# A change to a kernel

A Trainium2 kernel in raw Bass for eight cores. Each change is traced through the code before it is run; then its result is given, and at the end why.

## The inputs

From the reference program:

~~~python
kernel_name = 'mk_seq_preln_d1_jaxref_1024_e77b6c'
~~~

The reference program's inputs, by name, type and shape, before any split over the cores:

~~~text
L0_attn_x: float32 [8, 4096, 1024]
L0_attn_norm_weight: float32 [1024]
L0_attn_w_qkv: float32 [384, 1024]
L0_attn_temperature: float32 [8, 1, 1]
L0_attn_w_out: float32 [1024, 128]
L0_ffn_W_Q: float32 [1024, 1024]
L0_ffn_W_K: float32 [1024, 1024]
L0_ffn_W_O: float32 [1024, 1024]
L0_ffn_W_inv: float32 [1024, 1024]
L0_ffn_V_fwd: float32 [8, 1024, 64]
L0_ffn_W_fwd: float32 [8, 1024, 64]
L0_ffn_U_fwd: float32 [8, 1024, 64]
L0_ffn_b_fwd: float32 [8, 1024]
L0_ffn_V_inv: float32 [8, 1024, 64]
L0_ffn_W_inv_exp: float32 [8, 1024, 64]
L0_ffn_U_inv: float32 [8, 1024, 64]
L0_ffn_b_inv: float32 [8, 1024]
L0_ffn_router_w1: float32 [1024, 1024]
L0_ffn_router_b1: float32 [1024]
L0_ffn_router_w2: float32 [8, 1024]
L0_ffn_router_b2: float32 [8]
L0_ffn_alpha_bi: float32 []
L0_ffn_expert_bias: float32 [8]
~~~

## The kernel

This version passes the check below. Parts that the changes do not touch are left out, as marked.

~~~python
import numpy as np
import concourse.bass as bass
import concourse.mybir as mybir
from concourse.bass_utils import run_bass_kernel_spmd
F32 = mybir.dt.float32
BF16 = mybir.dt.bfloat16
AF = mybir.ActivationFunctionType
ALU = mybir.AluOpType
AX = mybir.AxisListType
D = 1024
T = 4096
NCH = 8
HEADS = 8
KEXP = 8
KR = 512
TILE = 512
NT = T // TILE
EPS_LN = 1e-5
EPS_RMS = 1e-6
def _pack_cm(m):
    r, c = m.shape
    return np.ascontiguousarray(
        m.reshape(r // 128, 128, c).transpose(1, 0, 2).reshape(128, -1))
def _pack_halves(m):
    p = _pack_cm(m).reshape(128, NCH, 2, 512)
    return np.ascontiguousarray(p.transpose(0, 2, 1, 3).reshape(128, -1))
def _tiles(xb):
    return np.ascontiguousarray(
        xb.reshape(NT, TILE, NCH, 128).transpose(0, 3, 2, 1).reshape(NT * 128, NCH * TILE))
def _host_prep(inp):
# ... lines 31 to 58 left out
    for name, key in (("r2b", "router_b2"), ("eb", "expert_bias")):
        col = np.zeros((128, 1), dtype=np.float32)
        col.reshape(4, 32)[:, 0:16] = np.tile(g["L0_ffn_" + key].reshape(8), 2)
# ... lines 62 to 66 left out
    al[:, 8:16] = alpha
    w["alpha16"] = al.reshape(128, 1)
    w["ident"] = np.eye(128, dtype=np.float32)
    mask = np.full((128, 128), -30000.0, dtype=np.float32)
    for h in range(HEADS):
        mask[16 * h:16 * h + 16, 16 * h:16 * h + 16] = 0.0
    w["mask"] = mask
    token = 128 * np.arange(4)[:, None, None] + 32 * np.arange(4)[None, None, :] + np.arange(32)[None, :, None]
    nv = 1.0 / (TILE * np.arange(NT)[None, None, :, None] + token[:, :, None, :] + 1.0)
    w["nvinv"] = np.repeat(nv.reshape(128, NT * 4, 1), 2, axis=2).reshape(128, -1).astype(np.float32)
    return xs, w
FOLD = {"UO": 0, "hF": 16, "M": 32, "vF": 48, "hI": 56, "vI": 72, "C": 80, "BF": 88, "BI": 96, "end": 104}
def _pieces():
    order = []
    for t in range(NT):
        order += [("x", t, 0), ("x", t, 1)]
    for q in (0, 2):
        order += [("U", q), ("U", q + 1), ("WOT", q), ("WOT", q + 1)]
    order += [("R1T", q) for q in range(2)]
    order += [("WQ", q) for q in range(4)]
    order += [("R1T", q) for q in range(2, 4)]
    return {p: i for i, p in enumerate(order)}
PIECE = _pieces()
def rch(ap_, c, w=TILE):
    return ap_[:, c * w:(c + 1) * w]
PROJ_AT = [(), (0,), (1, 2), (), (3,), (4, 5), (6, 7), ()]
def _vorder():
    order = []
    for s in range(NT):
        for k in range(NCH):
            if s + 1 < NT:
                order += [(s + 1, "proj", p) for p in PROJ_AT[k]]
        if s >= 1:
            order += [(s - 1, "out", k) for k in range(NCH)]
        for k in range(NCH):
            order += [(s, "yw", k), (s, "xv", k)]
    order += [(NT - 1, "out", k) for k in range(4)]
    return {g: i for i, g in enumerate(order)}
VSLOT = _vorder()
SQ_ALL = 3
END_BANKS = (0, 1, 2, 7)
def vslot(s, what, k):
    return VSLOT[(s, what, k)]
def build_program():
    nc = bass.Bass("TRN2", target_bir_lowering=False)
    dx = nc.dram_tensor("xT", [NT * 128, NCH * TILE], F32, kind="ExternalInput").ap()
    dout = nc.dram_tensor("outT", [NT * 128, NCH * TILE], F32, kind="ExternalOutput").ap()
    dwts = nc.dram_tensor("wts_by_expert", [NT, 32, TILE], BF16).ap()
    dw = {}
    for name, shape in [
        ("wqkvT", [128, NCH * 384]), ("woutT", [128, 1024]),
        ("WQ", [128, NCH * D]), ("WK", [128, NCH * D]), ("WIN", [128, NCH * D]),
        ("WINT", [128, NCH * D]), ("R1T", [128, NCH * D]), ("WOT", [128, NCH * D]),
        ("U", [128, NCH * D]), ("bT", [128, NCH * 32]), ("R2", [128, 2 * NCH * 32]),
        ("Vf", [128, NCH * KR]), ("Wf", [128, NCH * KR]),
        ("Vix", [128, NCH * KR]), ("Wiy", [128, NCH * KR]),
        ("gamma", [128, 8]), ("r1b", [128, 8]), ("temp", [128, 1]),
        ("r2b", [128, 1]), ("eb", [128, 1]), ("alpha", [128, 1]), ("alpha16", [128, 1]),
        ("ident", [128, 128]), ("mask", [128, 128]), ("nvinv", [128, NT * 8]),
    ]:
        dw[name] = nc.dram_tensor(name, shape, F32, kind="ExternalInput").ap()
    def sb(name, shape, dtype):
        return nc.alloc_sbuf_tensor(name, shape, dtype).ap()
    AhF = sb("AhF", [128, NCH * D], BF16)
    AhI = sb("AhI", [128, NCH * D], BF16)
    AvFI = sb("AvFI", [128, 2 * NCH * KR], BF16)
    AvF, AvI = AvFI[:, 0:NCH * KR], AvFI[:, NCH * KR:2 * NCH * KR]
    R1Tb = nc.alloc_sbuf_tensor("R1Tb", [128, NCH * D], BF16)
    Bfi = R1Tb.ap()
    R1Tb = R1Tb.ap()
    BF, BI = Bfi[:, 0:NCH * KR], Bfi[:, NCH * KR:2 * NCH * KR]
    UO = sb("UO", [128, NCH * D], BF16)
# ... lines 139 to 143 left out
    m2b = sb("m2b", [128, TILE], F32)
    varb = sb("varb", [128, TILE], F32)
    ssb0 = sb("ssb0", [128, TILE], F32)
# ... lines 147 to 149 left out
    nvinvS = sb("nvinvS", [128, NT * 8], F32)
    negid = sb("negid", [128, 128], BF16)
    invd = sb("invd", [128, 128], BF16)
# ... lines 153 to 156 left out
    epsB = sb("epsB", [128, 1], F32)
    maskS = sb("maskS", [128, 128], F32)
# ... lines 159 to 163 left out
    r2bS = sb("r2bS", [128, 1], F32)
    ebS = sb("ebS", [128, 1], F32)
    bias2 = sb("bias2", [128, 1], F32)
    alphaS = sb("alphaS", [128, 1], F32)
    alpha16 = sb("alpha16S", [128, 1], F32)
    nqk = sb("nqk", [128, 2 * NT], F32)
    sqn = sb("sqn", [128, 2], F32)
    rqk = sb("rqk", [128, 2], F32)
    sclq = sb("sclq", [128, 1], F32)
    smx1 = sb("smx1", [128, 1], F32)
    smx2 = sb("smx2", [128, 1], F32)
    carry = sb("carry", [128, NCH], F32)
    smxM = sb("smxM", [128, 8], F32)
    sumM = sb("sumM", [128, 8], F32)
    smxQ = sb("smxQ", [128, 8], F32)
    wts = sb("wts", [128, 128], BF16)
    wtsT = sb("wtsT", [128, 128], BF16)
    lgsb = sb("lgsb", [128, 128], F32)
    lgT = sb("lgT", [128, 128], F32)
    SBUF_TOP = 229344
    base = (nc._sbuf_addr_for_side("left") + 31) // 32 * 32
    KB = 1024
    def at(name, shape, dtype, off):
        size = int(np.prod(shape[1:])) * mybir.dt.size(dtype)
        assert base + off + size <= SBUF_TOP, (name, base + off + size - SBUF_TOP)
        return nc.alloc_sbuf_tensor_at(name, shape, dtype, offset=base + off).ap()
# ... lines 190 to 213 left out
    Ab = at("Ab", [128, 128], BF16, 53 * KB)
    ybuf = [at("ybuf0", [128, NCH * TILE], F32, 64 * KB),
            at("ybuf1", [128, NCH * TILE], F32, 0),
            at("ybuf2", [128, NCH * TILE], F32, 16 * KB)]
    cumS = at("cumS", [128, NCH * TILE], F32, 32 * KB)
    P2 = at("P2", [128, NCH * TILE], BF16, 48 * KB)
    yn = [at("yn0", [128, NCH * TILE], BF16, 88 * KB), at("yn1", [128, NCH * TILE], BF16, 56 * KB)]
    hsb = [at(f"hsb{i}", [128, TILE], BF16, (80 + i if i < 6 else 94 + i) * KB) for i in range(8)]
    accM = at("accM", [128, TILE], F32, 86 * KB)
    hiM = at("hiM", [128, TILE], BF16, 96 * KB)
    loM = at("loM", [128, TILE], BF16, 97 * KB)
    hiS = at("hiS", [128, TILE], BF16, 98 * KB)
    loS = at("loS", [128, TILE], BF16, 99 * KB)
    bank = [nc.alloc_psum_tensor(f"pb{i}", [128, 512], F32).ap() for i in range(8)]
    bank16 = [x.bitcast(BF16) for x in bank]
    names = (
        "ld_wqkv0", "ld_wqkv1", "ld_gamma", "ld_temp", "ld_mask", "ld_identf", "ld_r1b", "ld_r2b", "ld_eb",
        "ld_alpha", "ld_alpha16", "ld_nvinv", "ld_identb", "ld_wout", "ld_R2", "ld_bT",
        "ld_WINT", "ld_Vf", "ld_Vix", "ld_WIN", "ld_Wiy",
        "ld_WK", "ld_Wf", "st_in0", "st_in1", "st_in2", "st_in3", "st_in4", "st_in5", "st_cast", "y_in0", "y_in1", "y_in2", "out_st",
        "consts", "wq_gv", "wq_ga", "wq_mean", "wq_c", "a_msq", "a_sq", "a_sqv", "a_m2", "a_var", "a_ln", "a_s",
        "a_qkv", "a_ev", "a_tr", "a_trs", "a_gram", "a_nsq",
        "eth", "n_sum", "n_sqrt", "n_max", "n_rec", "n_scl", "t_rk", "rk_row", "t_col", "colsb",
        "s_scale", "s_mask", "s_max", "s_exp", "s_sum", "s_rec", "s_A", "t_wat", "wat",
        "t_bO", "bO", "bias2", "fold_mm", "fold_a", "fold_v", "proj0", "res0",
        "sq", "sumM", "sumS", "hiM", "hiS", "splitM", "splitS", "negm", "msq", "negm_sb", "m2",
        "var", "ln", "rstd", "cen", "norm", "h_mm", "gelu", "lg_mm", "lg_ev", "lt", "smax", "ssub", "sexp",
        "ssum", "srec", "snv", "wprod", "wts", "w_out", "wfm", "w_in", "wmul", "e_mm", "e_ev", "v_mm", "v_ev", "carry",
    )
    S = {n: nc.alloc_semaphore(n) for n in names}
    def tensor_program(e):
        def cast(*piece):
            e.wait_ge(S["st_cast"], PIECE[piece] + 1)
        def a_stats(t, h):
            b = t % 2
            if t >= 2 and h == 0:
# ... lines 250 to 260 left out
        def a_qkv(t, oc, h):
            g = 3 * t + oc
            cast("x", t, h)
            if g >= 4 and h == 0:
                e.wait_ge(S["a_ev"], g - 3)
            for c in range(4 * h, 4 * h + 4):
                if g == 0:
                    e.wait_ge(S["wq_c"], c + 1)
                i = e.matmul(bank[2 + g % 4], wqc[:, c * 384 + oc * 128:c * 384 + (oc + 1) * 128],
                             rch(x16[t % 3], c), start=(c == 0), stop=(c == NCH - 1))
            if h == 1:
                i.then_inc(S["a_qkv"], 1)
        def a_transpose(t):
            e.wait_ge(S["a_ev"], 3 * t + 2)
            if t >= 1:
                e.wait_ge(S["a_trs"], t)
            for k in range(4):
                e.transpose(bank16[6][:, k * 256:k * 256 + 128],
                            qk[t % 2][:, k * 128:(k + 1) * 128], identb)
                i = e.transpose(bank16[6][:, k * 256 + 128:k * 256 + 256],
                                qk[t % 2][:, TILE + k * 128:TILE + (k + 1) * 128], identb)
            i.then_inc(S["a_tr"], 1)
        def a_gram(t):
            e.wait_ge(S["a_trs"], t + 1)
            for k in range(4):
                i = e.matmul(bank[7][:, 0:128], trs[t % 2][:, k * 256:k * 256 + 128],
                             trs[t % 2][:, k * 256 + 128:k * 256 + 256],
                             start=(t == 0 and k == 0), stop=(t == NT - 1 and k == 3))
            i.then_inc(S["a_gram"], 1)
        e.wait_ge(S["consts"], 1)
        for c in range(NCH):
            e.wait_ge(S["wq_gv" if c < 6 else "wq_ga"], c % 6 + 1)
            i = e.matmul(bank[7][:, 0:384], invd, wqc[:, c * 384:(c + 1) * 384], start=(c == 0),
                         stop=(c == NCH - 1))
# ... lines 295 to 306 left out
        a_stats(1, 1)
        e.wait_ge(S["ld_identb"], 16)
        for t in range(1, NT):
            if t >= 2:
# ... lines 311 to 321 left out
        def fold_group(g, lhs, lw, lo, rhs, rw, ro):
            if g >= 4:
                e.wait_ge(S["fold_a" if g % 2 == 0 else "fold_v"], (g - 4) // 2 + 1)
            for c in range(NCH):
                i = e.matmul(bank[g % 4], lhs[:, c * lw + lo:c * lw + lo + 128],
                             rhs[:, c * rw + ro:c * rw + ro + 512] if rw < D else
                             rhs.rearrange("p (q c n) -> p q c n", q=4, c=NCH)[:, ro // 256:ro // 256 + 2, c, :],
                             start=(c == 0), stop=(c == NCH - 1))
            i.then_inc(S["fold_mm"], 1)
        def fold_wide(name, k0, k1, lhs, rhs):
            for k in range(k0, k1):
                if name == "M":
                    fold_group(FOLD[name] + k, lhs, D, (k % 8) * 128, rhs, D, (k // 8) * 512)
                elif name == "hF":
                    if k in (0, 2, 4, 6):
                        cast("WQ", k // 2)
                    fold_group(FOLD[name] + k, lhs, 256, (k % 8) // 2 * 2048 + (k % 2) * 128, rhs, 512,
                               (k // 8) * 4096)
                elif name == "UO":
                    fold_group(FOLD[name] + k, lhs, 512, (k % 8) // 4 * 4096 + (k % 4) * 128,
                               rhs, 512, (k // 8) * 4096)
                else:
                    fold_group(FOLD[name] + k, lhs, D, (k % 8) * 128, rhs, 512, (k // 8) * 4096)
        def fold_narrow(name, lhs, rhs):
            for k in range(NCH):
                if name == "vF":
                    fold_group(FOLD[name] + k, lhs, 256, k // 2 * 2048 + (k % 2) * 128, rhs, KR, 0)
                else:
                    fold_group(FOLD[name] + k, lhs, D, k * 128, rhs, KR, 0)
        def mean(s):
            e.wait_ge(S["splitM"], s + 1)
            if s >= 1:
                e.wait_ge(S["var"], s)
            e.matmul(bank[7], negid, hiM, start=True, stop=False)
            e.matmul(bank[7], negid, loM, start=False, stop=True).then_inc(S["negm"], 1)
        def squares(s):
            e.wait_ge(S["splitS"], s + 1)
            e.wait_ge(S["negm_sb"], s + 1)
            e.matmul(bank[7], invd, hiS, start=True, stop=False)
            e.matmul(bank[7], invd, loS, start=False, stop=True).then_inc(S["msq"], 1)
        e.wait_ge(S["a_var"], NT)
        cast("WOT", 1)
        fold_wide("UO", 0, 1, Ub, WOTb)
        a_gram(NT - 1)
        fold_wide("UO", 1, 4, Ub, WOTb)
        cast("U", 3)
        fold_wide("UO", 4, 6, Ub, WOTb)
        e.wait_ge(S["n_rec"], 1)
        e.wait_ge(S["ld_identf"], 16)
# ... lines 371 to 375 left out
        e.wait_ge(S["rk_row"], 1)
        e.matmul(bank[5][:, 0:128], ones1F, rkrow, start=True, stop=True).then_inc(S["t_col"], 1)
        fold_wide("UO", 10, 16, Ub, WOTb)
        e.wait_ge(S["ld_bT"], 16)
        e.wait_ge(S["colsb"], 1)
        for half in range(2):
# ... lines 382 to 389 left out
        e.wait_ge(S["s_A"], 1)
        e.wait_ge(S["ld_wout"], 16)
        for half in range(2):
            e.matmul(bank[6 + half], Ab, woutb[:, half * 512:(half + 1) * 512], start=True,
                     stop=True).then_inc(S["t_wat"], 1)
        fold_wide("hF", 2, 6, WQb, R1Tb)
        e.wait_ge(S["wat"], 2)
        e.wait_ge(S["bO"], 1)
        for oc in range(NCH):
            if oc >= 2:
                e.wait_ge(S["res0"], oc - 1)
            e.matmul(bank[4 + oc % 2], WATb[:, oc * 128:(oc + 1) * 128], vfm[:, 0:TILE], start=True,
                     stop=True).then_inc(S["proj0"], 1)
            if oc == 2:
                cast("R1T", 3)
            fold_wide("hF", 6 + oc, 7 + oc, WQb, R1Tb)
        fold_wide("hF", 14, 16, WQb, R1Tb)
        e.wait_ge(S["ld_WINT"], 16)
        fold_wide("M", 0, 16, WINTb, WQb)
        mean(0)
        e.wait_ge(S["ld_Vf"], 16)
        fold_narrow("vF", WQb, Vfb)
        squares(0)
        e.wait_ge(S["fold_a"], FOLD["vF"] // 2)
        e.wait_ge(S["fold_v"], FOLD["vF"] // 2)
        fold_wide("hI", 0, 16, Mb, R1Tb)
        e.wait_ge(S["ld_Vix"], 16)
        fold_narrow("vI", Mb, Vixb)
        e.wait_ge(S["ld_WIN"], 16)
        e.wait_ge(S["ld_Wiy"], 16)
        fold_narrow("C", WINb, Wiyb)
        e.wait_ge(S["ld_WK"], 16)
        e.wait_ge(S["ld_Wf"], 16)
        fold_narrow("BF", WKb, Wfb)
        e.wait_ge(S["fold_a"], FOLD["BF"] // 2)
        e.wait_ge(S["fold_v"], FOLD["BF"] // 2)
        fold_narrow("BI", WKb, Cb)
        def v_bank(g):
            if g >= 4:
                e.wait_ge(S["v_ev"], g - 3)
            return 3 + g % 4
        def h_group(s, br, jc):
            n = 16 * s + (8 if br else 0) + jc
            if n >= 2:
                e.wait_ge(S["gelu"], n - 1)
            w = AhI if br else AhF
            for c in range(NCH):
                i = e.matmul(bank[n % 2], w[:, c * D + jc * 128:c * D + (jc + 1) * 128],
                             rch(yn[s % 2], c), start=(c == 0), stop=(c == NCH - 1))
            i.then_inc(S["h_mm"], 1)
        def logits(s, b):
            e.wait_ge(S["gelu"], 16 * s + 4 * b + 4)
            if b == 0 and s >= 1:
                e.wait_ge(S["lg_ev"], s)
            for k in range(4 * b, 4 * b + 4):
                for j in range(4):
                    i = e.matmul(bank[2][32 * j:32 * j + 32, 0:128], rch(R2b, k, 32), rch(hsb[k % 8], j, 128),
                                 start=(k == 0), stop=(k == 15), tile_position=(0, 32 * j))
            i.then_inc(S["lg_mm"], 1)
        def proj(s, oc):
            k = v_bank(vslot(s, "proj", oc))
            e.matmul(bank[k], WATb[:, oc * 128:(oc + 1) * 128], vfm[:, s * TILE:(s + 1) * TILE],
                     start=True, stop=True).then_inc(S["v_mm"], 1)
        def branch_mm(s, what, kc):
            k = v_bank(vslot(s, what, kc))
            wide = (BF, BI) if what == "yw" else (AvF, AvI)
            w = wide[kc // 4]
            for c in range(NCH):
                i = e.matmul(bank[k], w[:, c * KR + (kc % 4) * 128:c * KR + (kc % 4 + 1) * 128],
                             rch(yn[s % 2], c), start=(c == 0), stop=(c == NCH - 1))
            i.then_inc(S["v_mm"], 1)
        def end_out(dst, dc, k0, k1, start, stop):
            for kc in range(k0, k1):
                if dc == 0:
                    e.wait_ge(S["wmul"], NCH * (NT - 1) + kc + 1)
                i = e.matmul(dst, UO[:, kc * D + dc * 128:kc * D + (dc + 1) * 128], rch(P2, kc),
                             start=(start and kc == k0), stop=(stop and kc == k1 - 1))
            return i
        def end_bias(dst, dc, start, stop):
            j = dc % 4
            return e.matmul(dst, bO[32 * j:32 * j + 32, (dc // 4) * 128:(dc // 4 + 1) * 128],
                            wfm[32 * j:32 * j + 32, :], start=start, stop=stop, tile_position=(32 * j, 0))
        def out_group(s, dc):
            k = v_bank(vslot(s, "out", dc))
            for kc in range(NCH):
                if dc == 0:
                    e.wait_ge(S["wmul"], NCH * s + kc + 1)
                e.matmul(bank[k], UO[:, kc * D + dc * 128:kc * D + (dc + 1) * 128], rch(P2, kc),
                         start=(kc == 0), stop=False)
        def out_bias(s, i):
            e.wait_ge(S["wfm"], 16 * (s + 1))
            for j in range(4):
                k = 3 + vslot(s, "out", 4 * i + j) % 4
                e.matmul(bank[k], bO[32 * j:32 * j + 32, i * 128:(i + 1) * 128], wfm[32 * j:32 * j + 32, :],
                         start=False, stop=True, tile_position=(32 * j, 0)).then_inc(S["v_mm"], 1)
        e.wait_ge(S["ld_R2"], 16)
        for s in range(NT):
            more, last = s + 1 < NT, s + 1 == NT
            e.wait_ge(S["norm"], NCH * (s + 1))
            for jc in range(NCH):
                if s == 0 and jc < 2:
                    e.wait_ge(S["fold_a" if jc == 0 else "fold_v"], FOLD["end"] // 2 - 1)
                h_group(s, 0, jc)
                if s == 0 and jc == 1:
                    e.wait_ge(S["fold_a"], FOLD["end"] // 2)
                    e.wait_ge(S["fold_v"], FOLD["end"] // 2)
                if more:
                    for k in PROJ_AT[jc]:
                        proj(s + 1, k)
            for half in range(2):
# ... lines 500 to 502 left out
                    out_bias(s - 1, half)
                    for b in ((0, 1), (2,))[half]:
                        logits(s, b)
                for jc in range(4 * half, 4 * half + 4):
                    h_group(s, 1, jc)
                    if s == 0 and jc % 4 == 0:
                        for b in ((0, 1), (2,))[half]:
                            logits(s, b)
                    if more and jc == 3:
                        mean(s + 1)
                    if more and jc == 5:
                        squares(s + 1)
            for kc in range(NCH):
                branch_mm(s, "yw", kc)
                if kc == 0:
                    logits(s, 3)
                branch_mm(s, "xv", kc)
        e.wait_ge(S["lg_ev"], NT)
        e.wait_ge(S["gelu"], 16 * NT)
        e.wait_ge(S["var"], NT)
        for dc in range(4):
            end_out(bank[v_bank(vslot(NT - 1, "out", dc))], dc, 0, 4, True, False)
# ... lines 525 to 527 left out
        for dc in range(4):
            end_bias(bank[3 + vslot(NT - 1, "out", dc) % 4], dc, False, True).then_inc(S["v_mm"], 1)
        for dc in range(4, 8):
            end_bias(bank[END_BANKS[dc % 4]], dc, True, False)
        for dc in range(4, 8):
            end_out(bank[END_BANKS[dc % 4]], dc, 0, 8, False, True).then_inc(S["e_mm"], 1)
    def vector_program(e):
        for ap_, val in ((negid, -1.0 / 1024.0), (invd, 1.0 / 1024.0), (ones1F, 1.0), (onesCol, 1.0),
# ... lines 536 to 538 left out
        def a_sq_tail(t):
            part = slice(5 * TILE, NCH * TILE)
            e.wait_ge(S["st_cast"], PIECE[("x", t, 1)] + 1)
            e.wait_ge(S["a_msq"], 2 * t)
            e.tensor_mul(xsq[:, part], x16[t % 3][:, part], x16[t % 3][:, part]).then_inc(S["a_sqv"], 1)
# ... lines 544 to 555 left out
        def a_var(t):
            e.wait_ge(S["a_msq"], 2 * t + 2)
            e.wait_ge(S["a_m2"], t + 1)
            if t >= 1:
                e.wait_ge(S["a_ln"], t)
            e.tensor_sub(varb[64:128, :], bank[t % 2][64:128, :], m2b[64:128, :]).then_inc(S["a_var"], 1)
        def a_qkv(t):
            e.wait_ge(S["a_s"], 2 * (t + 1))
            for oc in range(3):
                g = 3 * t + oc
                e.wait_ge(S["a_qkv"], g + 1)
                if oc < 2 and t >= 2:
                    e.wait_ge(S["a_tr"], t - 1)
                    e.wait_ge(S["a_nsq"], 2 * (t - 2) + oc + 1)
                dst = vfm[:, t * TILE:(t + 1) * TILE] if oc == 2 else rch(qk[t % 2], oc)
                e.tensor_mul(dst, bank[2 + g % 4], ssb[t % 2]).then_inc(S["a_ev"], 1)
        def a_trs(t):
            e.wait_ge(S["a_tr"], t + 1)
            if t >= 2:
                e.wait_ge(S["a_gram"], t - 1)
            e.tensor_copy(trs[t % 2], bank16[6]).then_inc(S["a_trs"], 1)
# ... lines 577 to 587 left out
        a_trs(NT - 1)
        def fold_ev(g):
            e.wait_ge(S["fold_mm"], g + 1)
            if g < FOLD["hF"] and g % 8 >= 4:
                e.wait_ge(S["ld_alpha"], 16)
                e.tensor_scalar_mul(fold_dst(g), bank[g % 4], alphaS).then_inc(S["fold_v"], 1)
            else:
                e.tensor_copy(fold_dst(g), bank[g % 4]).then_inc(S["fold_v"], 1)
        def add_squares(s, half):
            e.wait_ge(S["sq"], NCH * (s + 1))
            if s >= 1:
                e.wait_ge(S["ln"], s)
            part = slice(half * 256, (half + 1) * 256)
            e.reduce_sum(varb[:, part], yn[s % 2].rearrange("p (c t) -> p t c", c=NCH)[:, part, :],
                         AX.X).then_inc(S["sumS"], 1)
        def split_squares(s):
            e.wait_ge(S["sumS"], 2 * (s + 1))
            if s >= 1:
                e.wait_ge(S["msq"], s)
            e.tensor_copy(hiS, varb).then_inc(S["hiS"], 1)
            e.wait_ge(S["hiS"], s + 1)
            e.tensor_sub(loS, varb, hiS).then_inc(S["splitS"], 1)
        def variance(s):
            e.wait_ge(S["msq"], s + 1)
            e.wait_ge(S["m2"], s + 1)
            e.wait_ge(S["splitS"], s + 1)
            e.tensor_sub(varb, bank[7], m2b).then_inc(S["var"], 1)
        e.wait_ge(S["a_nsq"], 2 * NT)
        e.reduce_sum(sqn, nqk.rearrange("p (s t) -> p s t", s=2), AX.X).then_inc(S["n_sum"], 1)
        e.wait_ge(S["n_sqrt"], 1)
        e.tensor_scalar_max(rqk, rqk, 1e-12).then_inc(S["n_max"], 1)
        e.wait_ge(S["n_max"], 1)
        e.reciprocal(rqk, rqk).then_inc(S["n_rec"], 1)
        e.wait_ge(S["n_rec"], 1)
        e.wait_ge(S["eth"], 1)
        e.tensor_mul(sclq, rqk[:, 0:1], ethS).then_inc(S["n_scl"], 1)
# ... lines 624 to 631 left out
        e.wait_ge(S["ld_mask"], 16)
        e.tensor_add(simsb, simsb, maskS).then_inc(S["s_mask"], 1)
        e.wait_ge(S["s_mask"], 1)
        e.reduce_max(smx1, simsb, AX.X, negate=True).then_inc(S["s_max"], 1)
        fold_ev(11)
        e.wait_ge(S["s_exp"], 1)
        e.reduce_sum(smx2, simsb, AX.X).then_inc(S["s_sum"], 1)
        e.wait_ge(S["s_sum"], 1)
        e.reciprocal(smx2, smx2).then_inc(S["s_rec"], 1)
# ... lines 641 to 649 left out
        e.wait_ge(S["ld_eb"], 16)
        e.tensor_add(bias2, r2bS, ebS).then_inc(S["bias2"], 1)
        fold_ev(19)
        fold_ev(21)
        e.wait_ge(S["y_in0"], 16)
        for oc in range(NCH):
            e.wait_ge(S["proj0"], oc + 1)
            e.tensor_add(rch(ybuf[0], oc), rch(ybuf[0], oc), bank[4 + oc % 2]).then_inc(S["res0"], 1)
            if oc % 2 == 1:
                fold_ev(22 + oc)
        for g in range(31, 49, 2):
            fold_ev(g)
        add_squares(0, 0)
        fold_ev(49)
        fold_ev(51)
        add_squares(0, 1)
        split_squares(0)
        for g in range(53, 61, 2):
            fold_ev(g)
        variance(0)
        for g in range(61, FOLD["end"], 2):
            fold_ev(g)
        def residual(s, oc):
            g = vslot(s, "proj", oc)
            e.wait_ge(S["v_mm"], g + 1)
            y = rch(ybuf[s % 3], oc)
            e.tensor_add(y, y, bank[3 + g % 4]).then_inc(S["v_ev"], 1)
        def scan(s, kc):
            g = vslot(s, "yw", kc)
            n = NCH * s + kc
            e.wait_ge(S["v_mm"], g + 1)
            if s >= 1:
                e.wait_ge(S["carry"], n - 7)
                e.wait_ge(S["wmul"], n - 7)
            e.tensor_tensor_scan(rch(cumS, kc), onesCol.broadcast_to([128, TILE]), bank[3 + g % 4],
                                 carry[:, kc:kc + 1] if s > 0 else 0.0, ALU.mult,
                                 ALU.add).then_inc(S["v_ev"], 1)
            e.wait_ge(S["v_ev"], g + 1)
            e.tensor_copy(carry[:, kc:kc + 1],
                          rch(cumS, kc)[:, TILE - 1:TILE]).then_inc(S["carry"], 1)
        def product(s, kc):
            g = vslot(s, "xv", kc)
            e.wait_ge(S["v_mm"], g + 1)
            e.wait_ge(S["carry"], NCH * s + kc + 1)
            e.tensor_mul(rch(cumS, kc), rch(cumS, kc), bank[3 + g % 4]).then_inc(S["v_ev"], 1)
        def weighted(s, kc):
            e.wait_ge(S["w_in"], 32 * (s + 1))
            e.wait_ge(S["v_ev"], vslot(s, "xv", kc) + 1)
            e.tensor_mul(rch(P2, kc), rch(cumS, kc), rch(P2, kc)).then_inc(S["wmul"], 1)
        def logits_out(s):
            e.wait_ge(S["lg_mm"], 4 * (s + 1))
            e.tensor_scalar_add(lgsb, bank[2][:, 0:128], bias2).then_inc(S["lg_ev"], 1)
        def logits_by_token(s):
            e.wait_ge(S["lg_ev"], s + 1)
            e.transpose(lgT, lgsb).then_inc(S["lt"], 1)
        def by_expert(ap_):
            return ap_.rearrange("p (b z) -> p b z", z=32)[:, :, 0:16].rearrange("p b (r e) -> p b r e", r=2)
        def by_group(ap_):
            return ap_.rearrange("p (b r) -> p b r", r=2)
        def spread8(ap_):
            return by_group(ap_).unsqueeze(3).broadcast_to([128, 4, 2, 8])
        def softmax_front(s):
            e.wait_ge(S["lt"], s + 1)
            e.reduce_max(by_group(smxM), by_expert(lgT), AX.X, negate=True).then_inc(S["smax"], 1)
            e.wait_ge(S["smax"], s + 1)
            e.tensor_add(by_expert(wts), by_expert(lgT), spread8(smxM)).then_inc(S["ssub"], 1)
        def softmax_back(s):
            e.wait_ge(S["sexp"], s + 1)
            e.reduce_sum(by_group(sumM), by_expert(wts), AX.X).then_inc(S["ssum"], 1)
            e.wait_ge(S["ssum"], s + 1)
            e.reciprocal(sumM, sumM).then_inc(S["srec"], 1)
            e.wait_ge(S["srec"], s + 1)
            e.tensor_mul(smxQ, nvinvS[:, s * 8:(s + 1) * 8], sumM).then_inc(S["snv"], 1)
            e.wait_ge(S["snv"], s + 1)
            e.tensor_mul(by_expert(wts), by_expert(wts), spread8(smxQ)).then_inc(S["wprod"], 1)
# ... lines 725 to 728 left out
        def output(s, dc):
            g = vslot(s, "out", dc)
            e.wait_ge(S["v_mm"], g + 1)
            y = rch(ybuf[s % 3], dc)
            e.tensor_add(y, y, bank[3 + g % 4]).then_inc(S["v_ev"], 1)
        e.wait_ge(S["ld_nvinv"], 16)
        e.wait_ge(S["bias2"], 1)
        for s in range(NT):
# ... lines 737 to 744 left out
                    for p in PROJ_AT[k]:
                        residual(s + 1, p)
            if more:
                add_squares(s + 1, 0)
                add_squares(s + 1, 1)
            for dc in range(NCH):
                if s >= 1:
                    output(s - 1, dc)
                if more and dc == 3:
                    split_squares(s + 1)
            if more:
                variance(s + 1)
            for kc in range(NCH):
                scan(s, kc)
                if kc == 0:
                    logits_out(s)
                product(s, kc)
                if kc == 0:
                    logits_by_token(s)
                    softmax_front(s)
                if kc == 1:
                    softmax_back(s)
                if last and kc in (5, 7):
                    for k in range(2 * (kc - 5), 2 * (kc - 5) + 4):
# ... lines 769 to 775 left out
    def fold_dst(g):
        for name, dst, wide in (("BI", BI, False), ("BF", BF, False), ("C", Cb, False),
                                ("vI", AvI, False), ("hI", AhI, True), ("vF", AvF, False),
                                ("M", Mb, True), ("hF", AhF, True), ("UO", UO, True)):
            if g >= FOLD[name]:
                k = g - FOLD[name]
                return rch(dst, 2 * (k % 8) + k // 8 if wide else k)
    def scalar_program(e):
        def a_sq(t, h):
            part = slice(h * 2048, 4096 if h and t < SQ_ALL else 2048 + h * 512)
            if t == 0:
                e.wait_ge(S[f"st_in{h}"], 16)
                e.activation(xsq[:, part], stage[h], AF.Square).then_inc(S["a_sq"], 1)
                return
            e.wait_ge(S["st_cast"], PIECE[("x", t, h)] + 1)
            e.wait_ge(S["a_msq"], 2 * (t - 1) + h + 1)
            e.activation(xsq[:, part], x16[t % 3][:, part], AF.Square).then_inc(S["a_sq"], 1)
        def a_mean_square(t):
            e.wait_ge(S["a_msq"], 2 * t + 2)
            if t >= 1:
                e.wait_ge(S["a_s"], 2 * t)
            e.activation(m2b[64:128, :], bank[t % 2][0:64, :], AF.Square).then_inc(S["a_m2"], 1)
        def a_scale(t):
            e.wait_ge(S["a_var"], t + 1)
            e.activation(m2b[64:128, :], varb[64:128, :], AF.Ln, bias=epsA[64:128, :],
                         scale=1.0 + EPS_RMS).then_inc(S["a_ln"], 1)
            e.wait_ge(S["a_ln"], t + 1)
            if t >= 2:
                e.wait_ge(S["a_ev"], 3 * (t - 1))
            for rows in (slice(64, 128), slice(0, 64)):
                e.activation(ssb[t % 2][rows, :], m2b[64:128, :], AF.Exp, scale=-0.5).then_inc(S["a_s"], 1)
        def a_norm(t, side):
            e.wait_ge(S["a_ev"], 3 * t + side + 1)
            if t + side >= 1:
                e.wait_ge(S["a_nsq"], 2 * t + side)
            e.activation(nsqj, rch(qk[t % 2], side), AF.Square,
                         accum_out=nqk[:, side * NT + t:side * NT + t + 1]).then_inc(S["a_nsq"], 1)
        e.wait_ge(S["consts"], 1)
        e.wait_ge(S["ld_temp"], 16)
        e.activation(ethS, tempS, AF.Exp).then_inc(S["eth"], 1)
        e.wait_ge(S["ld_gamma"], 16)
        e.wait_ge(S["ld_wqkv1"], 16)
        for c in range(6, NCH):
            e.activation(rch(wqc, c, 384), rch(wqf, c, 384), AF.Copy,
                         scale=gammaS[:, c:c + 1]).then_inc(S["wq_ga"], 1)
        a_sq(0, 0)
        a_sq(0, 1)
# ... lines 823 to 838 left out
        a_norm(NT - 1, 1)
        def fold_ev(g):
            e.wait_ge(S["fold_mm"], g + 1)
            if g < FOLD["hF"] and g % 8 >= 4:
                e.wait_ge(S["ld_alpha"], 16)
                e.activation(fold_dst(g), bank[g % 4], AF.Copy, scale=alphaS).then_inc(S["fold_a"], 1)
            else:
                e.copy(fold_dst(g), bank[g % 4]).then_inc(S["fold_a"], 1)
# ... lines 847 to 858 left out
        e.wait_ge(S["s_max"], 1)
        e.activation(simsb, simsb, AF.Exp, bias=smx1).then_inc(S["s_exp"], 1)
        for g in (12, 14):
            fold_ev(g)
        e.wait_ge(S["ld_alpha16"], 16)
        e.wait_ge(S["t_bO"], 1)
        e.activation(bO, bank[4][:, 0:256], AF.Copy, scale=alpha16).then_inc(S["bO"], 1)
        for g in range(16, 30, 2):
            fold_ev(g)
        for c in range(NCH):
            fold_ev(30 + 2 * c)
            e.wait_ge(S["res0"], c + 1)
            e.activation(rch(yn[0], c), rch(ybuf[0], c), AF.Square).then_inc(S["sq"], 1)
        fold_ev(46)
        def mean_square(s):
            e.wait_ge(S["negm"], s + 1)
            e.activation(m2b, bank[7], AF.Square).then_inc(S["m2"], 1)
            e.activation(accM, bank[7], AF.Copy).then_inc(S["negm_sb"], 1)
        def scale(s):
            e.wait_ge(S["var"], s + 1)
            e.activation(m2b, varb, AF.Ln, bias=epsB).then_inc(S["ln"], 1)
            e.wait_ge(S["ln"], s + 1)
            if s >= 1:
                e.wait_ge(S["norm"], NCH * s)
            e.activation(ssb0, m2b, AF.Exp, scale=-0.5).then_inc(S["rstd"], 1)
        mean_square(0)
        for g in range(48, 62, 2):
            fold_ev(g)
        scale(0)
        e.activation(tabS, onesCol, AF.Gelu)
        for g in range(62, FOLD["end"], 2):
            fold_ev(g)
        def gelu(s, k):
            n = 16 * s + k
            e.wait_ge(S["h_mm"], n + 1)
            if n >= 8:
                e.wait_ge(S["lg_mm"], (n - 8) // 4 + 1)
            e.activation(hsb[n % 8], bank[n % 2], AF.Gelu,
                         bias=r1bS[:, k % 8:k % 8 + 1]).then_inc(S["gelu"], 1)
        def square(s, c):
            e.wait_ge(S["v_ev"], vslot(s, "proj", c) + 1)
            e.activation(rch(yn[s % 2], c), rch(ybuf[s % 3], c), AF.Square).then_inc(S["sq"], 1)
        e.wait_ge(S["ld_r1b"], 16)
        for s in range(NT):
            more = s + 1 < NT
            for jc in range(NCH):
                gelu(s, jc)
                if more and jc >= 1:
                    for k in PROJ_AT[jc - 1]:
                        square(s + 1, k)
            for jc in range(NCH):
                gelu(s, 8 + jc)
                if more and jc == 3:
                    mean_square(s + 1)
            if more:
                scale(s + 1)
            e.wait_ge(S["ssub"], s + 1)
            w16 = wts.rearrange("p (b z) -> p b z", z=32)[:, :, 0:16]
            e.activation(w16, w16, AF.Exp).then_inc(S["sexp"], 1)
            if more:
                e.activation(tabS, onesCol, AF.Gelu)
    def sync_program(e):
        def stage_in(src, *piece):
            n = PIECE[piece]
            if n >= 6:
                e.wait_ge(S["st_cast"], n - 5)
            if n in (6, 7):
                e.wait_ge(S["a_sq"], n - 5)
            e.dma_start(out=stage[n % 6], in_=src).then_inc(S[f"st_in{n % 6}"], 16)
        def x_load(t):
            for h in range(2):
                stage_in(dx[t * 128:(t + 1) * 128, h * 2048:(h + 1) * 2048], "x", t, h)
        def weight_load(name, q):
            stage_in(dw[name][:, q * 2048:(q + 1) * 2048], name, q)
        e.dma_start(out=gammaS, in_=dw["gamma"]).then_inc(S["ld_gamma"], 16)
        e.dma_start(out=tempS, in_=dw["temp"]).then_inc(S["ld_temp"], 16)
        for h in range(2):
            e.dma_start(out=wqf[:, h * 1536:(h + 1) * 1536],
                        in_=dw["wqkvT"][:, h * 1536:(h + 1) * 1536]).then_inc(S[f"ld_wqkv{h}"], 16)
        for t in range(3):
            x_load(t)
        for t in range(3, NT):
            x_load(t)
        for dst, name in ((identf, "ident"), (alphaS, "alpha"), (alpha16, "alpha16"), (r1bS, "r1b"),
                          (r2bS, "r2b"), (ebS, "eb"), (nvinvS, "nvinv"), (maskS, "mask")):
            key = {"ident": "ld_identf"}.get(name, "ld_" + name)
            e.dma_start(out=dst, in_=dw[name]).then_inc(S[key], 16)
        for q in (0, 2):
            for name in ("U", "WOT"):
                weight_load(name, q)
                weight_load(name, q + 1)
        for q in range(2):
            weight_load("R1T", q)
        for q in range(4):
# ... lines 953 to 955 left out
        def load(s):
            e.dma_start(out=ybuf[s % 3], in_=dx[s * 128:(s + 1) * 128, :]).then_inc(S[f"y_in{s % 3}"], 16)
        e.wait_ge(S["a_qkv"], 3 * NT)
        e.wait_ge(S["a_msq"], 2 * NT)
        load(0)
        e.wait_ge(S["fold_mm"], FOLD["BF"])
        load(1)
        e.wait_ge(S["fold_mm"], FOLD["BI"])
        load(2)
        def spread(s):
            e.wait_ge(S["wts"], s + 1)
            e.dma_start(out=dwts[s].rearrange("e (j c) -> j e c", j=4), in_=wtsT).then_inc(S["w_out"], 16)
            e.wait_ge(S["w_out"], 16 * (s + 1))
            if s >= 1:
                e.wait_ge(S["v_mm"], vslot(s - 1, "out", NCH - 1) + 1)
            for h in range(2):
                src = dwts[s][0:16, :].rearrange("(k h) t -> h k t", h=2)[h]
                e.dma_start(out=P2[64 * h:64 * h + 64, :].rearrange("p (k t) -> p k t", k=NCH),
                            in_=src.unsqueeze(0).broadcast_to([64, NCH, TILE])).then_inc(S["w_in"], 16)
            e.dma_start(out=wfm, in_=dwts[s].unsqueeze(0).broadcast_to([4, 32, TILE])).then_inc(S["wfm"], 16)
        for s in range(NT - 1):
            spread(s)
# ... lines 978 to 986 left out
        for dc in range(NCH):
# ... lines 988 to 991 left out
            e.dma_start(out=dout[s * 128:(s + 1) * 128, dc * TILE:(dc + 1) * TILE],
                        in_=rch(ybuf[s % 3], dc)).then_inc(S["out_st"], 16)
        e.wait_ge(S["out_st"], 64 * (NT - 1) + 16 * NCH)
    def gpsimd_program(e):
        def load(dst, name, key):
            e.dma_start(out=dst, in_=dw[name]).then_inc(S[key], 16)
        def stage_out(dst, *piece):
            n = PIECE[piece]
            e.wait_ge(S[f"st_in{n % 6}"], 16 * (n // 6 + 1))
            e.tensor_copy(dst, stage[n % 6]).then_inc(S["st_cast"], 1)
        def x_cast(t):
            if t >= 3:
                e.wait_ge(S["a_qkv"], 3 * (t - 2))
                e.wait_ge(S["a_sq"], 2 * (t - 2))
            for h in range(2):
                stage_out(x16[t % 3][:, h * 2048:(h + 1) * 2048], "x", t, h)
        def weight_cast(dst, name, q):
            stage_out(dst[:, q * 2048:(q + 1) * 2048], name, q)
# ... lines 1010 to 1028 left out
        def sum_chunks(s):
            y = ybuf[s % 3]
            for c in range(1, NCH):
                if s == 0:
                    e.wait_ge(S["res0"], c + 1)
                else:
                    e.wait_ge(S["v_ev"], vslot(s, "proj", c) + 1)
                if c == 1:
                    if s >= 1:
                        e.wait_ge(S["cen"], NCH * s)
                    e.tensor_add(accM, rch(y, 0), rch(y, 1)).then_inc(S["sumM"], 1)
                else:
                    e.wait_ge(S["sumM"], 7 * s + c - 1)
                    e.tensor_add(accM, accM, rch(y, c)).then_inc(S["sumM"], 1)
            e.wait_ge(S["sumM"], 7 * (s + 1))
            if s >= 1:
                e.wait_ge(S["negm"], s)
            e.tensor_copy(hiM, accM).then_inc(S["hiM"], 1)
            e.wait_ge(S["hiM"], s + 1)
            e.tensor_sub(loM, accM, hiM).then_inc(S["splitM"], 1)
        def normalise(s):
            y, out = ybuf[s % 3], yn[s % 2]
            e.wait_ge(S["negm"], s + 1)
            e.wait_ge(S["negm_sb"], s + 1)
            e.wait_ge(S["splitS"], s + 1)
            for c in range(NCH):
                e.tensor_add(rch(out, c), rch(y, c), accM).then_inc(S["cen"], 1)
            e.wait_ge(S["rstd"], s + 1)
            for c in range(NCH):
                e.wait_ge(S["cen"], NCH * s + c + 1)
                e.tensor_mul(rch(out, c), rch(out, c), ssb0).then_inc(S["norm"], 1)
        e.wait_ge(S["t_bO"], 1)
        load(WINTb, "WINT", "ld_WINT")
        load(Vfb, "Vf", "ld_Vf")
        load(Vixb, "Vix", "ld_Vix")
        sum_chunks(0)
        e.wait_ge(S["fold_mm"], FOLD["vF"])
        load(WINb, "WIN", "ld_WIN")
        e.wait_ge(S["fold_mm"], FOLD["hI"])
        load(Wiyb, "Wiy", "ld_Wiy")
        load(WKb, "WK", "ld_WK")
        normalise(0)
        e.wait_ge(S["fold_mm"], FOLD["C"])
        load(Wfb, "Wf", "ld_Wf")
        for s in range(1, NT):
# ... lines 1074 to 1095 left out
    return np.ascontiguousarray(np.stack(outs, axis=0))
~~~

## The check

Each version is built for the chip and then run in the instruction-level simulator with its race detector on. The run must end, and the outputs must be finite and agree with the reference within bounds. A version can fail by a data race, a semaphore race, a deadlock, NaN or inf, wrong values, a read of memory that it has not written, or a refusal by the build. The simulator fills memory that was never written with NaN and refuses most reads of bytes that still belong to an earlier tile.

## Change 1, to the kernel above

~~~diff
--- before.py
+++ after.py
@@ -73,6 +73,7 @@
     w["mask"] = mask
     token = 128 * np.arange(4)[:, None, None] + 32 * np.arange(4)[None, None, :] + np.arange(32)[None, :, None]
     nv = 1.0 / (TILE * np.arange(NT)[None, None, :, None] + token[:, :, None, :] + 1.0)
+    w["quad"] = np.tile(np.eye(32, dtype=np.float32) / D, (4, 4))
     w["nvinv"] = np.repeat(nv.reshape(128, NT * 4, 1), 2, axis=2).reshape(128, -1).astype(np.float32)
     return xs, w
 FOLD = {"UO": 0, "hF": 16, "M": 32, "vF": 48, "hI": 56, "vI": 72, "C": 80, "BF": 88, "BI": 96, "end": 104}
@@ -123,6 +124,7 @@
         ("gamma", [128, 8]), ("r1b", [128, 8]), ("temp", [128, 1]),
         ("r2b", [128, 1]), ("eb", [128, 1]), ("alpha", [128, 1]), ("alpha16", [128, 1]),
         ("ident", [128, 128]), ("mask", [128, 128]), ("nvinv", [128, NT * 8]),
+        ("quad", [128, 128]),
     ]:
         dw[name] = nc.dram_tensor(name, shape, F32, kind="ExternalInput").ap()
     def sb(name, shape, dtype):
@@ -173,6 +175,11 @@
     smx1 = sb("smx1", [128, 1], F32)
     smx2 = sb("smx2", [128, 1], F32)
     carry = sb("carry", [128, NCH], F32)
+    quadS = sb("quadS", [128, 128], F32)
+    red = sb("red", [128, 32], F32)
+    m2t = sb("m2t", [128, 16], F32)
+    vart = sb("vart", [128, 16], F32)
+    rst = sb("rst", [128, 16], F32)
     smxM = sb("smxM", [128, 8], F32)
     sumM = sb("sumM", [128, 8], F32)
     smxQ = sb("smxQ", [128, 8], F32)
@@ -220,15 +227,11 @@
     yn = [at("yn0", [128, NCH * TILE], BF16, 88 * KB), at("yn1", [128, NCH * TILE], BF16, 56 * KB)]
     hsb = [at(f"hsb{i}", [128, TILE], BF16, (80 + i if i < 6 else 94 + i) * KB) for i in range(8)]
     accM = at("accM", [128, TILE], F32, 86 * KB)
-    hiM = at("hiM", [128, TILE], BF16, 96 * KB)
-    loM = at("loM", [128, TILE], BF16, 97 * KB)
-    hiS = at("hiS", [128, TILE], BF16, 98 * KB)
-    loS = at("loS", [128, TILE], BF16, 99 * KB)
     bank = [nc.alloc_psum_tensor(f"pb{i}", [128, 512], F32).ap() for i in range(8)]
     bank16 = [x.bitcast(BF16) for x in bank]
     names = (
         "ld_wqkv0", "ld_wqkv1", "ld_gamma", "ld_temp", "ld_mask", "ld_identf", "ld_r1b", "ld_r2b", "ld_eb",
-        "ld_alpha", "ld_alpha16", "ld_nvinv", "ld_identb", "ld_wout", "ld_R2", "ld_bT",
+        "ld_alpha", "ld_alpha16", "ld_nvinv", "ld_quad", "ld_identb", "ld_wout", "ld_R2", "ld_bT",
         "ld_WINT", "ld_Vf", "ld_Vix", "ld_WIN", "ld_Wiy",
         "ld_WK", "ld_Wf", "st_in0", "st_in1", "st_in2", "st_in3", "st_in4", "st_in5", "st_cast", "y_in0", "y_in1", "y_in2", "out_st",
         "consts", "wq_gv", "wq_ga", "wq_mean", "wq_c", "a_msq", "a_sq", "a_sqv", "a_m2", "a_var", "a_ln", "a_s",
@@ -236,8 +239,8 @@
         "eth", "n_sum", "n_sqrt", "n_max", "n_rec", "n_scl", "t_rk", "rk_row", "t_col", "colsb",
         "s_scale", "s_mask", "s_max", "s_exp", "s_sum", "s_rec", "s_A", "t_wat", "wat",
         "t_bO", "bO", "bias2", "fold_mm", "fold_a", "fold_v", "proj0", "res0",
-        "sq", "sumM", "sumS", "hiM", "hiS", "splitM", "splitS", "negm", "msq", "negm_sb", "m2",
-        "var", "ln", "rstd", "cen", "norm", "h_mm", "gelu", "lg_mm", "lg_ev", "lt", "smax", "ssub", "sexp",
+        "sq", "sumM", "sumS", "turn", "red", "tok", "mrow", "m2",
+        "var", "ln", "rst", "rstd", "cen", "norm", "h_mm", "gelu", "lg_mm", "lg_ev", "lt", "smax", "ssub", "sexp",
         "ssum", "srec", "snv", "wprod", "wts", "w_out", "wfm", "w_in", "wmul", "e_mm", "e_ev", "v_mm", "v_ev", "carry",
     )
     S = {n: nc.alloc_semaphore(n) for n in names}
@@ -348,17 +351,11 @@
                     fold_group(FOLD[name] + k, lhs, 256, k // 2 * 2048 + (k % 2) * 128, rhs, KR, 0)
                 else:
                     fold_group(FOLD[name] + k, lhs, D, k * 128, rhs, KR, 0)
-        def mean(s):
-            e.wait_ge(S["splitM"], s + 1)
+        def token_sums(s):
+            e.wait_ge(S["red"], 2 * (s + 1))
             if s >= 1:
                 e.wait_ge(S["var"], s)
-            e.matmul(bank[7], negid, hiM, start=True, stop=False)
-            e.matmul(bank[7], negid, loM, start=False, stop=True).then_inc(S["negm"], 1)
-        def squares(s):
-            e.wait_ge(S["splitS"], s + 1)
-            e.wait_ge(S["negm_sb"], s + 1)
-            e.matmul(bank[7], invd, hiS, start=True, stop=False)
-            e.matmul(bank[7], invd, loS, start=False, stop=True).then_inc(S["msq"], 1)
+            e.matmul(bank[7][:, 0:32], quadS, red, start=True, stop=True).then_inc(S["tok"], 1)
         e.wait_ge(S["a_var"], NT)
         cast("WOT", 1)
         fold_wide("UO", 0, 1, Ub, WOTb)
@@ -406,10 +403,10 @@
         fold_wide("hF", 14, 16, WQb, R1Tb)
         e.wait_ge(S["ld_WINT"], 16)
         fold_wide("M", 0, 16, WINTb, WQb)
-        mean(0)
         e.wait_ge(S["ld_Vf"], 16)
         fold_narrow("vF", WQb, Vfb)
-        squares(0)
+        e.wait_ge(S["ld_quad"], 16)
+        token_sums(0)
         e.wait_ge(S["fold_a"], FOLD["vF"] // 2)
         e.wait_ge(S["fold_v"], FOLD["vF"] // 2)
         fold_wide("hI", 0, 16, Mb, R1Tb)
@@ -509,9 +506,7 @@
                         for b in ((0, 1), (2,))[half]:
                             logits(s, b)
                     if more and jc == 3:
-                        mean(s + 1)
-                    if more and jc == 5:
-                        squares(s + 1)
+                        token_sums(s + 1)
             for kc in range(NCH):
                 branch_mm(s, "yw", kc)
                 if kc == 0:
@@ -595,23 +590,39 @@
                 e.tensor_copy(fold_dst(g), bank[g % 4]).then_inc(S["fold_v"], 1)
         def add_squares(s, half):
             e.wait_ge(S["sq"], NCH * (s + 1))
-            if s >= 1:
-                e.wait_ge(S["ln"], s)
             part = slice(half * 256, (half + 1) * 256)
             e.reduce_sum(varb[:, part], yn[s % 2].rearrange("p (c t) -> p t c", c=NCH)[:, part, :],
                          AX.X).then_inc(S["sumS"], 1)
-        def split_squares(s):
-            e.wait_ge(S["sumS"], 2 * (s + 1))
+        def turn_sums(s):
             if s >= 1:
-                e.wait_ge(S["msq"], s)
-            e.tensor_copy(hiS, varb).then_inc(S["hiS"], 1)
-            e.wait_ge(S["hiS"], s + 1)
-            e.tensor_sub(loS, varb, hiS).then_inc(S["splitS"], 1)
+                e.wait_ge(S["tok"], s)
+            for k, src in ((1, varb), (0, accM)):
+                if k:
+                    e.wait_ge(S["sumS"], 2 * (s + 1))
+                else:
+                    e.wait_ge(S["sumM"], 7 * (s + 1))
+                    e.wait_ge(S["red"], 2 * s + 1)
+                e.transpose(m2b, src).then_inc(S["turn"], 1)
+                e.wait_ge(S["turn"], 2 * s + 2 - k)
+                e.reduce_sum(red[:, 16 * k:16 * k + 16], m2b.rearrange("p (b c) -> p b c", c=32),
+                             AX.X).then_inc(S["red"], 1)
+        def over_partitions(ap_):
+            return ap_.unsqueeze(2).broadcast_to([128, 16, 32])
+        def mean_row(s):
+            e.wait_ge(S["tok"], s + 1)
+            e.wait_ge(S["turn"], 2 * (s + 1))
+            e.transpose(accM.rearrange("p (b c) -> p b c", c=32),
+                        over_partitions(bank[7][:, 0:16])).then_inc(S["mrow"], 1)
         def variance(s):
-            e.wait_ge(S["msq"], s + 1)
             e.wait_ge(S["m2"], s + 1)
-            e.wait_ge(S["splitS"], s + 1)
-            e.tensor_sub(varb, bank[7], m2b).then_inc(S["var"], 1)
+            if s >= 1:
+                e.wait_ge(S["ln"], s)
+            e.tensor_sub(vart, bank[7][:, 16:32], m2t).then_inc(S["var"], 1)
+        def rstd_row(s):
+            e.wait_ge(S["rst"], s + 1)
+            if s >= 1:
+                e.wait_ge(S["norm"], NCH * s)
+            e.transpose(ssb0.rearrange("p (b c) -> p b c", c=32), over_partitions(rst)).then_inc(S["rstd"], 1)
         e.wait_ge(S["a_nsq"], 2 * NT)
         e.reduce_sum(sqn, nqk.rearrange("p (s t) -> p s t", s=2), AX.X).then_inc(S["n_sum"], 1)
         e.wait_ge(S["n_sqrt"], 1)
@@ -663,11 +674,16 @@
         fold_ev(49)
         fold_ev(51)
         add_squares(0, 1)
-        split_squares(0)
-        for g in range(53, 61, 2):
-            fold_ev(g)
+        fold_ev(53)
+        turn_sums(0)
+        fold_ev(55)
+        mean_row(0)
+        fold_ev(57)
         variance(0)
-        for g in range(61, FOLD["end"], 2):
+        fold_ev(59)
+        fold_ev(61)
+        rstd_row(0)
+        for g in range(63, FOLD["end"], 2):
             fold_ev(g)
         def residual(s, oc):
             g = vslot(s, "proj", oc)
@@ -751,11 +767,13 @@
                 if s >= 1:
                     output(s - 1, dc)
                 if more and dc == 3:
-                    split_squares(s + 1)
-            if more:
-                variance(s + 1)
+                    turn_sums(s + 1)
+                    mean_row(s + 1)
+                    variance(s + 1)
             for kc in range(NCH):
                 scan(s, kc)
+                if more and kc == 0:
+                    rstd_row(s + 1)
                 if kc == 0:
                     logits_out(s)
                 product(s, kc)
@@ -871,18 +889,21 @@
             e.activation(rch(yn[0], c), rch(ybuf[0], c), AF.Square).then_inc(S["sq"], 1)
         fold_ev(46)
         def mean_square(s):
-            e.wait_ge(S["negm"], s + 1)
-            e.activation(m2b, bank[7], AF.Square).then_inc(S["m2"], 1)
-            e.activation(accM, bank[7], AF.Copy).then_inc(S["negm_sb"], 1)
+            e.wait_ge(S["tok"], s + 1)
+            if s >= 1:
+                e.wait_ge(S["var"], s)
+            e.activation(m2t, bank[7][:, 0:16], AF.Square).then_inc(S["m2"], 1)
         def scale(s):
             e.wait_ge(S["var"], s + 1)
-            e.activation(m2b, varb, AF.Ln, bias=epsB).then_inc(S["ln"], 1)
+            if s >= 1:
+                e.wait_ge(S["rstd"], s)
+            e.activation(rst, vart, AF.Ln, bias=epsB).then_inc(S["ln"], 1)
             e.wait_ge(S["ln"], s + 1)
-            if s >= 1:
-                e.wait_ge(S["norm"], NCH * s)
-            e.activation(ssb0, m2b, AF.Exp, scale=-0.5).then_inc(S["rstd"], 1)
+            e.activation(rst, rst, AF.Exp, scale=-0.5).then_inc(S["rst"], 1)
+        for g in range(48, 56, 2):
+            fold_ev(g)
         mean_square(0)
-        for g in range(48, 62, 2):
+        for g in range(56, 62, 2):
             fold_ev(g)
         scale(0)
         e.activation(tabS, onesCol, AF.Gelu)
@@ -940,7 +961,7 @@
         for t in range(3, NT):
             x_load(t)
         for dst, name in ((identf, "ident"), (alphaS, "alpha"), (alpha16, "alpha16"), (r1bS, "r1b"),
-                          (r2bS, "r2b"), (ebS, "eb"), (nvinvS, "nvinv"), (maskS, "mask")):
+                          (r2bS, "r2b"), (ebS, "eb"), (nvinvS, "nvinv"), (maskS, "mask"), (quadS, "quad")):
             key = {"ident": "ld_identf"}.get(name, "ld_" + name)
             e.dma_start(out=dst, in_=dw[name]).then_inc(S[key], 16)
         for q in (0, 2):
@@ -1040,19 +1061,12 @@
                 else:
                     e.wait_ge(S["sumM"], 7 * s + c - 1)
                     e.tensor_add(accM, accM, rch(y, c)).then_inc(S["sumM"], 1)
-            e.wait_ge(S["sumM"], 7 * (s + 1))
-            if s >= 1:
-                e.wait_ge(S["negm"], s)
-            e.tensor_copy(hiM, accM).then_inc(S["hiM"], 1)
-            e.wait_ge(S["hiM"], s + 1)
-            e.tensor_sub(loM, accM, hiM).then_inc(S["splitM"], 1)
         def normalise(s):
             y, out = ybuf[s % 3], yn[s % 2]
-            e.wait_ge(S["negm"], s + 1)
-            e.wait_ge(S["negm_sb"], s + 1)
-            e.wait_ge(S["splitS"], s + 1)
+            e.wait_ge(S["mrow"], s + 1)
+            e.wait_ge(S["sumS"], 2 * (s + 1))
             for c in range(NCH):
-                e.tensor_add(rch(out, c), rch(y, c), accM).then_inc(S["cen"], 1)
+                e.tensor_sub(rch(out, c), rch(y, c), accM).then_inc(S["cen"], 1)
             e.wait_ge(S["rstd"], s + 1)
             for c in range(NCH):
                 e.wait_ge(S["cen"], NCH * s + c + 1)
~~~

### Trace

1. The hunks in order.
 - `_host_prep` adds `w["quad"]`, a 4×4 tiling of eye(32)/1024. `dw` gains `quad` [128,128].
 - SBUF gains `quadS`, `red`, `m2t`, `vart`, `rst`. `hiM/loM/hiS/loS` at 96–99 KB go.
 - Semaphores: out go `hiM hiS splitM splitS negm msq negm_sb`; in come `ld_quad turn red tok mrow rst`.
 - Tensor: `mean` and `squares` become one `token_sums` into `bank[7][:, 0:32]`.
 - Vector: `turn_sums`, `mean_row`, a narrow `variance` and `rstd_row`.
 - Scalar: `mean_square` writes `m2t`; `scale` works in `rst`.
 - Sync loads `quadS`. Gpsimd drops the split and subtracts `accM`.

2. Is the arithmetic the same? The 32×32 block transpose gives m2b[32i+r, 32b+c] = src[32i+c, 32b+r]. The sum over c gives red[32i+r, b], the sum over quadrant i for token 32b+r. The `quadS` matmul adds the partitions congruent mod 32 and divides by 1024, so tok[m, b] belongs to token 32b + m%32 on all four quadrants. Columns 0:16 come from k=0 (`accM`), 16:32 from k=1 (`varb`). `mean_row` transposes the value broadcast along c, giving accM[p, 32b+r] = mean of token 32b+r. The sign is now positive and gpsimd uses `tensor_sub`. Variance is `bank[7][:, 16:32] - m2t`, and exp(-0.5·ln(var+eps)) is turned the same way. Values agree, and fp32 replaces the hi/lo split.

3. Are the operands legal? `bank[7][:, 0:32]` is 128 bytes within one bank, with fp32 output and `start=True, stop=True`. `variance` takes one PSUM tensor (`bank[7]`) and one SBUF tensor (`m2t`), within the one-PSUM-input limit. Transposes stay within 32×32 blocks, and fp32 already goes through `e.transpose(lgT, lgsb)`. `mean_row` adds a PSUM source with step 0. PSUM reads of any dtype are allowed for VectorE; the Trainium skill does not say anything against a repeated source in that transpose. SBUF growth is 832 bytes per partition, and the total cannot be formed because allocations are left out.

4. Who writes `quadS` first? Sync loads it with key `ld_quad`; PE waits `ld_quad >= 16` before `token_sums(0)`. The host key is `quad`, matching `dw`. The remaining lines of `_host_prep` and the input passing are left out.

5. `m2b` and `red` within one tile, s=0. The k=1 pass waits `sumS >= 2`, transposes, turn=1, waits turn >= 1, reduces, red=1. The k=0 pass waits sumM >= 7 and red >= 1, transposes, turn=2, waits 2, reduces, red=2. Thus `m2b` is not overwritten before its reduce has finished. For s=1 the first transpose waits tok >= 1; that matmul waited red >= 2, which closes both the `m2b` and the `red` reuse. At s=7 the numbers are tok >= 7 and red 16. Phase A wrote `m2b` on ScalarE; vector's `a_qkv(7)` waited a_s >= 16, after those accesses.

6. `varb` lost its `ln` wait. Its reader is now the k=1 transpose, and vector waited for its `turn` before going on. ScalarE now reads `vart` instead. Closed by `e.wait_ge(S["turn"], 2 * s + 2 - k)`.

7. `accM` has two writers. Gpsimd's sums end at sumM 7(s+1), which the transpose awaits. `mean_row` then waits turn >= 2(s+1) before overwriting. `normalise` waits mrow >= s+1. The next `sum_chunks` waits cen >= 8(s+1). All ordered.

8. Small buffers. `m2t` is rewritten after var >= s; `vart` after ln >= s; `rst` after rstd >= s; `ssb0` after norm >= 8s. Ln to Exp is separated by `ln >= s+1`. `normalise` overwrites `yn` only after sumS >= 2(s+1), the readers of the squares.

9. `bank[7]`: PE rewrites it after var >= s. `variance` waits m2, so the ScalarE read has finished, and it follows `mean_row` on VectorE's strict FIFO. But are `mean_row` and `mean_square` ordered with one another? Vector waits tok and turn; scalar waits tok and var >= s. At s=0 both become ready on tok=1 and both read `bank[7][:, 0:16]`. Nothing separates them. The PSUM page of the Trainium skill says that a ScalarE read against a VectorE read on one bank × quadrant collides on the chip. Formerly ScalarE made both reads of the mean, and `variance` came after through `msq` and `m2`. Both accesses are reads, so no byte depends on their order; only a check of bank occupancy, as opposed to conflicting bytes, would reject this. It stays open as a risk.

10. Deadlock at the start? PE runs g=48..55, then `token_sums(0)`. g=55 needs 51 evicted, g=54 needs 50; scalar evicts 48..54 before `mean_square(0)`. Vector does 49, 51, squares, 53, `turn_sums(0)`, without needing tok. Then red=2, tok=1, and vector continues with 55, `mean_row`, 57, `variance`. hI g=59 needs 55, g=60 needs 56, g=61 needs 57; scalar gives 56 after `mean_square`. Vector evicts 59 and 61, then `rstd_row(0)` waits rst=1, which scalar gives after 60. No cycle. `normalise(0)` follows, then `ld_Wf` for BF.

11. Deadlock in a middle trip, s=3? PE half 0 issues outputs 0..3 of tile 2 and h_groups 0..3 of the second branch, then `token_sums(4)`. Vector evicts output(2,0..3) before `turn_sums(4)`, so red=10 is reached without anything from half 1. Scalar's squares finish before gelu(3,8). Scalar `mean_square(4)` follows gelu(3,11), which needs lg_mm 13, from `logits(3,0)`, already issued in half 0. PE half 1 then proceeds; h_group n=61 needs gelu 60, released by tok. Vector `mean_row(4)` and `variance(4)` need tok=5 and m2=5; both come. `rstd_row(4)` sits after scan(3,0) and needs gelu(3,15), then `scale(4)`; PE needs no later vector work for that. s=7 has no `more`, and the tail waits var >= 8, which is reached.

12. Removed waits. The visible uses of all seven dropped semaphores are gone. Parts of gpsimd and vector programs are left out and no use there can be seen.

13. Forecast: data, counts and progress hold on the printed lines. The riskiest new access is the pair of unordered reads of `bank[7]`; PE's rewrite of that bank is closed by `e.wait_ge(S["var"], s)`, but the readers themselves are not ordered. Being read against read, with equal values, it is more likely to go through a race detector than to stop it, so a pass is expected with B as the main alternative.

Verdict before the run: it passes the check (chance of passing: 60 in 100).

### Result

The version failed with a data race.

~~~text
PsumBankConflict: PSUM bank conflict (core 0): DVE READ(pb7) and the earlier Activation READ(pb7) both use PSUM bank 7, partitions 0-31, and nothing orders them: the earlier instruction is Activation instruction #110 and engine DVE is only synchronized with Activation instructions through #107.
Prior Instruction I-7350 : ACT Activation out=[dt.float32@m2t_set:[[16, 128], [1, 16]]] in=[dt.float32@pb7_set:[[512, 128], [1, 16]], 0, 1, 0] func=ActivationFunctionType.Square  update:S[m2]++1
Current Instruction I-5724 : DVE StreamTranspose out=[dt.float32@accM_86_set:[[512, 128], [1, 512]]] in=[dt.float32@pb7_set:[[512, 128], [1, 16], [0, 32]]]  update:S[mrow]++1
~~~

## Trying a fix

Step 9 found it: Activation I-7350, `mean_square` with `S[m2]++1`, and DVE I-5724, `mean_row` with `S[mrow]++1`, are its two unordered readers of pb7. The repair must put one after the other; `variance` already waits for `m2` directly behind `mean_row`, so that wait belongs before `mean_row`.

~~~diff
--- before.py
+++ after.py
@@ -612,4 +612,5 @@
             e.wait_ge(S["tok"], s + 1)
             e.wait_ge(S["turn"], 2 * (s + 1))
+            e.wait_ge(S["m2"], s + 1)
             e.transpose(accM.rearrange("p (b c) -> p b c", c=32),
                         over_partitions(bank[7][:, 0:16])).then_inc(S["mrow"], 1)
~~~

`m2` counts one per tile, so `s + 1` means that this tile's Activation read has ended. The next one waits for `var`, which follows `mean_row` on the Vector engine. No cycle arises: `mean_square` needs `tok` and the previous `var`, and at tile 0 only the even evictions through 54, nothing behind `mean_row`. The remaining risk is a later fault, in the step-0 transposes or the left-out lines, that the first stop hid. Chance of passing: 85 in 100.

The patched version passed the check.

The pass confirms that with `m2` awaited before the transpose the two reads no longer conflict, and that the new wait brings no deadlock; the patched version was not run on a chip. This cures the fault. The Vector read now starts only after the Activation read has ended, and the bank does not allow the two to overlap. The try's "directly behind `mean_row`" holds in the loop over the tiles; at tile 0 `fold_ev(57)` stands between `mean_row(0)` and `variance(0)`, which does not change the repair. The older `m2` wait in `variance` is now redundant but harmless. The printed lines show no other place to mend.

## Why change 1 failed

The deciding rule is in the message and the PSUM page of the Trainium skill: two engines on one bank × quadrant must be ordered, reads against reads included. Before the change PE's second use also waited `negm_sb`, so both ScalarE reads had ended before `variance` could start.

A chip would be harmed when the reads overlap: the page reports `PSUM_COLLISION`, status 1004 and mostly wrong data. This kernel on a chip: not run.

The trace in hindsight. Step 9 found the exact pair and the page's rule, and wrote "Nothing separates them". Its "no byte depends on their order" is false for a chip, where colliding reads mostly return wrong data. Its next words, "only a check of bank occupancy, as opposed to conflicting bytes, would reject this", describe the kind of check that did reject it. The wrong judgement is in step 13, which took "read against read, with equal values" as a reason to expect a pass. The check's list names a data race and does not limit it to conflicting bytes, and the page lists ScalarE-read with VectorE-read as colliding with wrong data. Together with `e.wait_ge(S["m2"], s + 1)` standing only after the transpose, these pointed to a failure before the run.

Step 11 has an off-by-one: "h_group n=61 needs gelu 60, released by tok". The 60th gelu is gelu(3,11), which ScalarE issues before `mean_square(4)`; n=62 is the first group held behind it. The no-deadlock conclusion still stands, since `tok` is reached without half 1. The trace named no second fault, and the patched version showed none.

To carry over. When a change gives one PSUM bank readers on both ScalarE and VectorE, check that a semaphore orders the two reads with each other and not only with PE's write. Two unordered reads of one bank × quadrant from two engines already count as a conflict.
